# A change to a kernel

A Trainium2 kernel in raw Bass. Each change is traced through the code before it is run; then its result is given, and at the end why.

## The inputs

From the reference program:

~~~python
kernel_name = 'mk_gnn_resnorm_d2_gnn_r16_3ba587'
~~~

The reference program's inputs, by name, type and shape:

~~~text
x: float32 [625, 512]
src: int32 [20625]
dst: int32 [20625]
edge_type_2: int32 [20625]
L0_gnn_W: float32 [512, 512]
L0_gnn_b: float32 [512]
L0_gnn_gamma: float32 [512]
L0_gnn_beta: float32 [512]
L1_gnn_basis1: float32 [30, 512, 512]
L1_gnn_att1: float32 [2, 30]
L1_gnn_gate_w1: float32 [2, 512, 1]
L1_gnn_root1: float32 [512, 512]
L1_gnn_bias1: float32 [512]
L1_gnn_basis2: float32 [30, 512, 512]
L1_gnn_att2: float32 [2, 30]
L1_gnn_gate_w2: float32 [2, 512, 1]
L1_gnn_root2: float32 [512, 512]
L1_gnn_bias2: float32 [512]
~~~

## The kernel

This version passes the check below. Parts that the changes do not touch are left out, as marked.

~~~python
import itertools
from contextlib import ExitStack
import numpy as np
import concourse.bass as bass
from concourse import mybir
F32 = mybir.dt.float32
F32R = mybir.dt.float32r
F16 = mybir.dt.float16
BF16 = mybir.dt.bfloat16
U16 = mybir.dt.uint16
I32 = mybir.dt.int32
ALU = mybir.AluOpType
ACT = mybir.ActivationFunctionType
AX = mybir.AxisListType
P = 128
N = 625
D = 512
E = 20625
NB = 30
R = 2
PC = 125
NC = N // PC
KC = D // P
N2 = N + 1
HALF = ((0, 320), (320, N2 - 320))
T = -(-E // P)
G = 6
NG = T // G
SG = 3
NW = T // SG
W = 16
WIN = R * W
BW = N - 1 + W
ROWS = T // 2
V_GATE, V_BIAS1, V_B, V_GAMMA, V_BETA, NV = 0, 2 * R, 2 * R + 1, 2 * R + 2, 2 * R + 3, 2 * R + 4
assert T == NG * G and T == 2 * ROWS and G == 2 * SG
KB = 16
MB = D // KB
CH = 8
SUB = 4
JB = MB // CH
BG = P // KB
RING = 4
OH = 3 * G
KEYS = NC * WIN
PLACES = PC + PC % 2
WBLK = 6
EPS = 1e-5
WIDE = PC // 16 * 16
SWAPPED = [i ^ 1 for i in range(32)]
FAR = 1024.0
ROUNDING = 1.5 * 2.0 ** 23
def gnn_block(nc, x, src, dst, etype, W0, b0, gamma, beta,
              basis1, att1, gate1, root1, bias1, basis2, att2, gate2, root2, bias2, out):
    ctx = ExitStack()
    def sem(name):
        return ctx.enter_context(nc.semaphore(name))
    def sb(name, shape, dt, scope=ctx):
        return scope.enter_context(nc.sbuf_tensor(name, shape, dt))
    def share(*phases):
        def length(tensors):
            return sum(int(np.prod(shape[1:])) * (2 if dt in (F16, BF16, U16) else 4) for _, shape, dt in tensors)
# ... lines 63 to 74 left out
    with ctx:
# ... lines 76 to 97 left out
        B, edgeT, key, key2, base_b, beyond, vec_rows_q, hlT = (
            reg_x[n] for n in ("B", "edgeT", "key", "key2", "base_b", "beyond", "vec_rows_q", "hlT"))
# ... lines 100 to 105 left out
        xT, z, AT, dinv_b, diag, x_sum, zg = (
            reg_z[n] for n in ("xT", "z", "AT", "dinv_b", "diag", "x_sum", "zg"))
# ... lines 108 to 110 left out
        w0T, hf, root1_lo, root1_hi, root2_raw, root2_lo, root2_hi = (
            reg_q[n] for n in ("w0T", "hf", "root1_lo", "root1_hi", "root2_raw", "root2_lo", "root2_hi"))
        xs = sb("xs", [PC, NC, D], F32)
# ... lines 114 to 131 left out
        S = sb("S", [P, 2, 2, SUB, KB, R], F32)
# ... lines 133 to 140 left out
        bn = sb("bn", [P, 4, KC], F32)
        lst = sb("lst", [PC, NC, 6], F32)
        lag = sb("lag", [PC, NC, 2], F32)
        lrs = sb("lrs", [PC, NC], F32)
        lnm = sb("lnm", [PC, 2, NC], F32)
        gate = sb("gate", [PC, 2, NC, R], F32)
        psM = ctx.enter_context(nc.psum_tensor("psM", [P, 4, 512], F32))
        psE = ctx.enter_context(nc.psum_tensor("psE", [P, 2, 512], F32))
        psW = ctx.enter_context(nc.psum_tensor("psW", [P, 2, 512], F32))
# ... lines 150 to 170 left out
        vchain = sem("vchain")
# ... lines 172 to 181 left out
        z_hi, z_ready = sem("z_hi"), sem("z_ready")
        deg_ready, diag_ready = sem("deg_ready"), sem("diag_ready")
        var_ready, rstd_ready = sem("var_ready"), sem("rstd_ready")
        bn_ready, gelu_done = sem("bn_ready"), sem("gelu_done")
        bb_ready = sem("bb_ready")
        x1_ready = sem("x1_ready")
        t_hi, t_ready = sem("t_hi"), sem("t_ready")
        root_hi, root_ready = sem("root_hi"), sem("root_ready")
        x1_turned = sem("x1_turned")
        gw_ready = sem("gw_ready")
        gate1_in, gate_q_ready, gate_dots = sem("gate1_in"), sem("gate_q_ready"), sem("gate_dots")
        gate_rows_ready, gate_ready = sem("gate_rows_ready"), sem("gate_ready")
        zg_hi, zg_ready = sem("zg_hi"), sem("zg_ready")
        h_sum = sem("h_sum")
        o_ready, out_done = sem("o_ready"), sem("out_done")
        x_pe = {}
        uses, releaser = {}, []
        AHEAD_OF_ATT = 2
        def use(name, by):
            uses[name] = len(releaser)
            releaser.append(by)
# ... lines 203 to 217 left out
        NBB = -(-NC * R * NC // 4)
        BB_STEPS = [[]] + [[b for b in (2 * i, 2 * i + 1) if b < NBB] for i in range(2 * KC - 1)]
# ... lines 220 to 230 left out
        ROWS_AT = {(0, 0): 0, (1, 0): 1}
        GATE_AT = {(0, 0): 0, (1, 0): 1}
        GATED = (range(0, HALF[0][1] // PC), range(HALF[0][1] // PC, NC))
# ... lines 234 to 247 left out
        def bank(name):
            return psM[:, uses[name] % 4, :]
        def wait_full(eng, name):
            eng.wait_ge(main_full, uses[name] + 1)
        def release(ins, name, by):
            assert releaser[uses[name]] == by
            ins.then_inc(free_act if by == "act" else free_dve, 1)
        def wait_free(pe, name):
            before = uses[name] - 4
            if before >= 0:
                by = releaser[before]
                pe.wait_ge(free_act if by == "act" else free_dve, releaser[:before + 1].count(by))
        def natural(ap):
            return ap.rearrange("p (k m) -> p m k", k=2 * KB)
        def in_q(ap):
            return ap.rearrange("p (m k) -> p m k", k=2 * KB)
        def q_as_natural(ap):
            return ap.rearrange("p (m k) -> p k m", k=2 * KB)
        def as_natural(ap):
            return ap.rearrange("p (k m) -> p k m", k=2 * KB)
        def bases(q):
            first = min(BG * q, NB - BG)
            return slice(first, first + BG)
        def own(q):
            return BG * q - bases(q).start
        SUMMED = (1, 2, 3)
        AT_ORDER = (1, 0, 2, 3, 4)
        def at_sums(c):
            at = SUMMED.index(c) * BW
            return oh_key[0:PC].rearrange("p t k -> p (t k)").bitcast(U16)[:, at:at + N2]
        def wait_at(eng, c):
            if c in SUMMED:
                eng.wait_ge(at_from_sum, SUMMED.index(c) + 1)
            else:
                eng.wait_ge(at_ready, [a for a in range(NC) if a not in SUMMED].index(c) + 1)
        FIRST_IN = 23
        def turned_from(i):
            what, c = turned[i]
            n = slice(c * PC, (c + 1) * PC)
            if what == "xT":
                return xT[:, :, n], bank(turned[i])[:, 0:KC * PC].rearrange("p (k n) -> p k n", k=KC)
            return w0T[:, c, :], bank(turned[i])
        def w_block(L, kc):
            b = L * KC + kc
            return w03[:, b % WBLK] if b % WBLK < 4 else w45[:, b % WBLK - 4]
        def w_full(pp, r):
            b = pp % WBLK
            return (w03_full[:, b] if b < 4 else w45_full[:, b - 4])[:, r, 1, :]
        def w_free(eng, pp):
            if pp == WBLK - 2:
                eng.wait_ge(adj_used, T)
            elif pp == WBLK - 1:
                eng.wait_ge(root_ready, KC)
            elif pp >= WBLK:
                eng.wait_ge(main_full, uses[("Z", 0, NC - 1, R - 1)] + 1)
        TURN_AT = {0: (AHEAD_OF_ATT,), 1: (AHEAD_OF_ATT + 1, NC - 1), 2: (NC, NC + 1), 3: (NC + 2, NC + 3)}
        XW_AT = (0, 0, 0, 0, 0, 1, 1, 2, 2, 3, 5, 5, 6, 8, 9, 9, 11, 11, 12, 13, 13, 14, 14, 15, 17, 18, 18)
        PARTS_AT = (0, 0, 0, 0, 2, 2, 4, 4, 6, 6, 6, 8, 8, 10, 12, 12, 12, 14, 14, 14, 16, 16, 18, 18, 18, 18, 20)
        MERGE_AT = 13
        MORE_AT = 20
        def edge_rows(eng, a, v, arrived):
            whole = E // (2 * P)
            eng.dma_start(rows_i[0:whole, a], v[0:whole * 2 * P].rearrange("(t h e) -> t h e", h=2, e=P)) \
                .then_inc(arrived, 16)
            eng.dma_start(rows_i[whole:ROWS, a].rearrange("t h e -> t (h e)")[:, 0:E - whole * 2 * P],
                          v[whole * 2 * P:E].rearrange("(t e) -> t e", t=1)).then_inc(arrived, 16)
        block = ctx.enter_context(nc.Block())
        @block.sync
        def _(sp):
            sp.wait_ge(rows_set, 3)
            edge_rows(sp, 1, dst, dst_in)
            for p in (slice(0, WIDE), slice(WIDE, PC)):
                sp.dma_start(xs[p], x.rearrange("(c p) o -> p c o", p=PC)[p]).then_inc(x_in, 16)
            for j in range(JB):
                sp.dma_start(w0_raw[32 * j:32 * j + 32], W0.rearrange("(k c j) o -> j k c o", k=2 * KB, c=KC)[j]) \
                    .then_inc(w0_in, 16)
            def load(n):
                L, c, q = n // (CH * SUB), n // SUB % CH, n % SUB
                if n >= RING:
                    sp.wait_ge(basis_used, n - RING + 1)
                rows = (basis1, basis2)[L][bases(q)].rearrange("b (k h c j) o -> c h (b k) (j o)", k=KB, h=2, c=KC)
                sp.dma_start(ring[:, n % RING].rearrange("p j o -> p (j o)"), rows[c // 2, c % 2]) \
                    .then_inc(basis_in[n % RING], 16)
            for n in range(2 * CH * SUB):
                load(n)
                if n == RING - 1:
                    for row, vec in ((V_GATE, gate1[:, :, 0]), (V_GATE + R, gate2[:, :, 0]), (V_BIAS1, bias1.unsqueeze(0)),
                                     (V_B, b0.unsqueeze(0)), (V_GAMMA, gamma.unsqueeze(0)), (V_BETA, beta.unsqueeze(0))):
                        sp.dma_start(vec_rows[row:row + vec.shape[0], :], vec).then_inc(vec_in, 16)
            for c in range(NC):
                sp.wait_ge(o_ready, c + 1)
                for p in (slice(0, WIDE), slice(WIDE, PC)):
                    sp.dma_start(out.rearrange("(c p) o -> p c o", p=PC)[p, c], xs[p, c]).then_inc(out_done, 16)
            sp.wait_ge(out_done, 16 * 2 * NC)
        @block.gpsimd
        def _(pool):
            chained = [0]
            def link(ins):
                chained[0] += 1
                ins.then_inc(pchain, 1)
                pool.wait_ge(pchain, chained[0])
            at = E % P
            for a, value in enumerate((-1, N - 1, 0)):
                nc.gpsimd.memset(rows_i[64:ROWS, a, 1, at:], value).then_inc(rows_set, 1)
            pool.wait_ge(rows_set, 3)
            link(nc.gpsimd.memset(ident[:], 0.0))
# ... lines 354 to 377 left out
            for i, r in itertools.product(range(2), range(R)):
                nc.gpsimd.tensor_tensor(S[:, i, :, :, :, r], mask_k[:].unsqueeze(1).unsqueeze(1).broadcast_to(shape),
                                        att_s[:].rearrange("p q l r -> p l q r")[:, :, :, (i + r) % R].unsqueeze(3)
                                        .broadcast_to(shape), ALU.mult).then_inc(s_ready, 1)
            pool.wait_ge(vec_in, 16 * 6)
            nc.gpsimd.tensor_copy(in_q(vec_rows_q[:]), natural(vec_rows[:])).then_inc(vec_permuted, 1)
            def inverse_root(t, width, by=rstd_ready):
                nc.gpsimd.tensor_tensor(t, t, mhalf[0:t.shape[0], 0:width], ALU.pow).then_inc(by, 1)
            pool.wait_ge(deg_ready, 1)
# ... lines 387 to 390 left out
            nc.gpsimd.tensor_tensor(diag[:], ident[0:PC, 0:PC].unsqueeze(1).broadcast_to(shape),
                                    dinv_p[:].unsqueeze(2).broadcast_to(shape), ALU.mult).then_inc(diag_ready, 1)
            for c in range(NC):
                wait_at(pool, c)
# ... lines 395 to 401 left out
            for f in range(KC):
                pool.wait_ge(var_ready, f + 1)
                inverse_root(bn[:, 2, f:f + 1], 1)
            def root1_low(k):
                pool.wait_ge(root_hi, k + 1)
                nc.gpsimd.tensor_tensor(in_q(root1_lo[:, k]), natural(root1_raw[:, k]), in_q(root1_hi[:, k].bitcast(F32)),
                                        ALU.subtract).then_inc(root_ready, 1)
            for c in range(NC):
                pool.wait_ge(var_ready, KC + 1 + c)
                link(nc.gpsimd.tensor_tensor(lrs[:, c:c + 1], lrs[:, c:c + 1], mhalf[0:PC, 0:1], ALU.pow))
                nc.gpsimd.tensor_tensor(lnm[:, 1, c:c + 1], lnm[:, 0, c:c + 1], lrs[:, c:c + 1], ALU.mult) \
                    .then_inc(rstd_ready, 1)
                if c == 3:
                    root1_low(0)
                    root1_low(1)
            for k in range(2, KC):
                root1_low(k)
            pool.wait_ge(t_ready, NC + 2 * KC)
            for kc in range(KC):
                for j in range(JB):
# ... lines 422 to 430 left out
        def _(pe):
            last = [None]
            def mm3(o, l_hi, l_lo, r_hi, r_lo, start, stop):
                nc.tensor.matmul(o, l_hi, r_hi, start=start, stop=False)
                nc.tensor.matmul(o, l_hi, r_lo, start=False, stop=False)
                last[0] = nc.tensor.matmul(o, l_lo, r_hi, start=False, stop=stop)
            def done():
                last[0].then_inc(main_full, 1)
            def basis_part(n):
                cc, q = n // SUB, n % SUB
# ... lines 441 to 454 left out
            def basis_upto(n):
                for i in range(parts_done[0], n + 1):
                    basis_part(i)
                parts_done[0] = max(parts_done[0], n + 1)
            pe.wait_ge(consts, 4)
            def edges_turned(name, a):
                wait_free(pe, name)
                for h in range(2):
                    last[0] = nc.tensor.transpose(bank(name)[:, h:T:2], rows_f[:, a, h, :],
                                                  ident[0:ROWS, 0:ROWS])
                done()
# ... lines 466 to 476 left out
            def turn(i):
                what, c = turned[i]
                pe.wait_ge(x_in if what == "xT" else w0_in, 32 if what == "xT" else 16 * JB)
                wait_free(pe, (what, c))
                for k in range(KC):
                    if what == "xT":
                        last[0] = nc.tensor.transpose(bank(("xT", c))[:, k * PC:(k + 1) * PC],
                                                      xs[:, c, k * P:(k + 1) * P], ident[0:PC, 0:PC])
                    else:
                        last[0] = nc.tensor.transpose(bank(("w0T", c))[:, k * P:(k + 1) * P],
                                                      w0_raw[:, k, c * P:(c + 1) * P], ident[:])
                done()
            def xw_part(i):
                c, k = i // KC, i % KC
                n = slice(c * PC, (c + 1) * PC)
                pe.wait_ge(in_turned, NC + 1 + k if c == 0 else NC + KC)
                if k == 0:
                    wait_free(pe, ("xw", c))
                last[0] = nc.tensor.matmul(bank(("xw", c))[0:PC, :], xT[:, k, n], w0T[:, k], start=(k == 0), stop=(k == KC - 1))
                if k == KC - 1:
                    done()
# ... lines 498 to 512 left out
            def xw_upto(n):
                for i in range(steps_done[0], n):
                    xw_part(i)
                steps_done[0] = max(steps_done[0], n)
# ... lines 517 to 569 left out
            def counts_turned(step):
                for b in BB_STEPS[step]:
                    wait_free(pe, ("bb", b))
                    o = bank(("bb", b)).bitcast(BF16)
                    for i, q in enumerate(range(4 * b, min(4 * b + 4, NC * R * NC))):
                        d, t, s = q // (R * NC), q // NC % R, q % NC
                        last[0] = nc.tensor.transpose(o[0:PC, i * P:i * P + PC],
                                                      B[:, s, t, d * PC:(d + 1) * PC].bitcast(BF16),
                                                      ident16[0:PC, 0:PC])
                    done()
            aggregate0(0, range(2))
            pe.wait_ge(diag_ready, 1)
            for i, (c0, c1) in enumerate(((0, 4), (4, NC))):
                wait_free(pe, ("dinv", i))
                for c in range(c0, c1):
                    last[0] = nc.tensor.matmul(bank(("dinv", i))[:, (c - c0) * PC:(c - c0 + 1) * PC],
                                               ones_f[0:PC, :], diag[:, c, :], start=True, stop=True)
                done()
            basis_upto(FIRST_IN)
            for step in range(2):
                counts_turned(step)
            for f in range(1, KC):
                for h in range(2):
                    aggregate0(f, (h,))
                    counts_turned(2 * f + h)
                basis_upto((None, FIRST_IN + 2, FIRST_IN + 3, FIRST_IN + 5)[f])
            def way_back(f, c):
                pe.wait_ge(gelu_done, f + 1)
                if f == 0:
                    wait_free(pe, ("g", c))
                last[0] = nc.tensor.transpose(bank(("g", c))[0:PC, f * P:(f + 1) * P],
                                              hf[:, f, c * PC:(c + 1) * PC], ident[:])
                if f == KC - 1:
                    done()
            for f in range(KC):
                for c in range(NC - 1):
                    way_back(f, c)
            basis_upto(31)
            for f in range(KC):
                way_back(f, NC - 1)
            def x1_turns(c):
                pe.wait_ge(x1_ready, c + 1)
                if c >= 2:
                    pe.wait_ge(t_ready, c - 1)
                for k in range(KC):
                    last[0] = nc.tensor.transpose(psE[:, c % 2, k * PC:(k + 1) * PC], xs[:, c, k * P:(k + 1) * P],
                                                  ident[0:PC, 0:PC])
                last[0].then_inc(x1_turned, 1)
            def gate_rows_of(h):
                a, n = HALF[h]
                pe.wait_ge(gw_ready, 1)
                pe.wait_ge(t_ready, NC + (h + 1) * KC)
                wait_free(pe, ("gate_rows", h))
                for k in range(KC):
                    for i in range(2):
                        last[0] = nc.tensor.matmul(bank(("gate_rows", h))[0:2 * R, 0:n],
                                                   gw_hl[:, 1, k].rearrange("p i r -> p (i r)"),
                                                   h_hl[:, i, k, a:a + n], start=(k + i == 0),
                                                   stop=(k == KC - 1 and i == 1))
                done()
            def gates_turned(h):
                pe.wait_ge(gate_rows_ready, h + 1)
                wait_free(pe, ("gate", h))
                for i, d in enumerate(GATED[h]):
                    last[0] = nc.tensor.matmul(bank(("gate", h))[0:PC, R * i:R * i + R],
                                               gate_rows[:, d * PC:(d + 1) * PC], pair_sum[:], start=True, stop=True)
                done()
            def z_product(L, c, r, ks):
                hl = (hlT, h_hl)[L]
                n = slice(c * PC, (c + 1) * PC)
                if ks.start == 0:
                    wait_free(pe, ("Z", L, c, r))
                for k in ks:
                    pe.wait_ge(w_lo, R * (KC * L + k) + r + 1)
                    w = w_block(L, k)
                    mm3(bank(("Z", L, c, r))[0:PC, :], hl[:, 0, k, n], hl[:, 1, k, n], w[:, r, 0], w[:, r, 1],
                        k == 0, k == KC - 1)
                if ks.stop == KC:
                    done()
            x1_turns(0)
            basis_upto(32)
            pe.wait_ge(t_ready, 1)
            for r in range(R):
                z_product(0, 0, r, range(0, KC - 1))
            x1_turns(1)
            for r in range(R):
                z_product(0, 0, r, range(KC - 1, KC))
            basis_upto(35)
            for c in range(1, NC):
                pe.wait_ge(t_ready, c + 1)
                for r in range(R):
                    z_product(0, c, r, range(KC))
                    if r == 0 and c + 1 < NC:
                        x1_turns(c + 1)
                    basis_upto(35 + 2 * (R * (c - 1) + r + 1))
# ... lines 665 to 707 left out
        def _(act):
# ... lines 709 to 715 left out
            def link(ins):
                chained[0] += 1
                ins.then_inc(achain, 1)
                act.wait_ge(achain, chained[0])
            def w_first(pp):
                act.wait_ge(basis_used, SUB * (2 * pp + 1))
                if pp:
                    act.wait_ge(w_merged, pp)
                for r in range(R):
                    nc.scalar.activation(half[:, r, :], psW[:, 0, :], ACT.Copy, scale=mask_h[:, r:r + 1]) \
                        .then_inc(w_half, 1)
            def w_high(pp):
                w_free(act, pp)
                for r in range(R):
                    act.wait_ge(w_both, R * pp + r + 1)
                    nc.scalar.activation(w_block(pp // KC, pp % KC)[:, r, 0, :], w_full(pp, r), ACT.Copy).then_inc(w_hi, 1)
            for a, arrived in ((0, src_in), (2, etype_in)):
                act.wait_ge(arrived, 16 * 2)
                nc.scalar.activation(rows_f[:, a], rows_i[:, a], ACT.Copy).then_inc(side_rows, 1)
            wait_full(act, "dst")
            link(nc.scalar.activation(edgeT[:, 1, :], bank("dst")[:, 0:T], ACT.Copy))
# ... lines 737 to 740 left out
            for c in range(NC):
                nc.scalar.activation(B[:, c, 0, c * PC:(c + 1) * PC], ident[0:PC, 0:PC], ACT.Copy).then_inc(b_zero, 1)
            def turned_out(i):
                wait_full(act, turned[i])
                to, ps = turned_from(i)
                nc.scalar.activation(to, ps, ACT.Copy).then_inc(free_act, 1)
                act.wait_ge(free_act, releaser[:uses[turned[i]] + 1].count("act"))
                act.sem_inc(in_turned, 1)
            def xw_out(c):
                wait_full(act, ("xw", c))
                release(nc.scalar.activation(xw[:, c, :], bank(("xw", c))[0:PC, :], ACT.Copy), ("xw", c), "act")
# ... lines 752 to 766 left out
            for c in SUMMED:
                act.wait_ge(at_sum, SUMMED.index(c) + 1)
                nc.scalar.activation(AT[:, c], at_sums(c), ACT.Copy).then_inc(at_from_sum, 1)
            xw_out(4)
            wait_full(act, "vec")
# ... lines 772 to 775 left out
            for c in range(NC):
                act.wait_ge(dinv_ready, 1 if c == 0 else 2)
                nc.scalar.activation(z[:, 0, c, :], xw[:, c, :], ACT.Copy, scale=dinv_p[:, c:c + 1]).then_inc(z_hi, 1)
            for i, (c0, c1) in enumerate(((0, 4), (4, NC))):
                wait_full(act, ("dinv", i))
# ... lines 781 to 785 left out
            for f in range(KC + 1):
                if f == KC - 1:
                    act.wait_ge(gate1_in, 16 * R)
                    for r in range(R):
                        nc.scalar.activation(in_q(gate_q[:, r]), natural(gate_raw[0:PC, r]), ACT.Copy) \
                            .then_inc(gate_q_ready, 1)
                for b in [b for step in BB_STEPS[2 * f:2 * f + 2] for b in step]:
                    n = min(4, NC * R * NC - 4 * b)
                    wait_full(act, ("bb", b))
                    release(nc.scalar.activation(BB[:, 4 * b * PC:(4 * b + n) * PC].rearrange("p (b n) -> p b n", b=n),
                                                 bank(("bb", b)).bitcast(U16)[0:PC, 0:n * P]
                                                 .rearrange("p (b n) -> p b n", b=n)[:, :, 0:PC], ACT.Copy),
                            ("bb", b), "act")
                if f == 1:
                    w_high(1)
                if f == KC:
                    w_high(2)
                if f:
                    act.wait_ge(bn_ready, f)
                    nc.scalar.activation(hf[:, f - 1, :], hf[:, f - 1, :], ACT.Gelu, bias=bn[:, 1, f - 1:f],
                                         scale=bn[:, 0, f - 1:f]).then_inc(gelu_done, 1)
            w_first(3)
            def root1_high(k):
                act.wait_ge(root1_in, 16 * KC * JB)
                wait_full(act, ("g", NC - 1))
                nc.scalar.activation(in_q(root1_hi[:, k]), natural(root1_raw[:, k]), ACT.Copy).then_inc(root_hi, 1)
            def x1_out(c):
                act.wait_ge(rstd_ready, KC + 1 + c)
                nc.scalar.activation(xs[:, c, :], x_sum[:, c, :], ACT.Identity, bias=lnm[:, 1, c:c + 1],
                                     scale=lrs[:, c:c + 1]).then_inc(x1_ready, 1)
            def x1_hi(c):
                act.wait_ge(x1_turned, c + 1)
                nc.scalar.activation(hlT[:, 0, :, c * PC:(c + 1) * PC],
                                     psE[:, c % 2, 0:KC * PC].rearrange("p (k n) -> p k n", k=KC),
                                     ACT.Copy).then_inc(t_hi, 1)
            act.wait_ge(free_act, releaser[:uses[("bb", NBB - 1)] + 1].count("act"))
            nc.scalar.activation(gate[:, 1, 0], mhalf[0:PC, 0:R], ACT.Sigmoid)
            x1_out(0)
            x1_hi(0)
            x1_out(1)
            w_high(3)
            def rows_out(h):
                a, n = HALF[h]
                wait_full(act, ("gate_rows", h))
                link(nc.scalar.activation(gate_rows[:, a:a + n], bank(("gate_rows", h))[0:2 * R, 0:n], ACT.Copy))
                act.sem_inc(free_act, 1)
                act.sem_inc(gate_rows_ready, 1)
            def gates_of(h):
                wait_full(act, ("gate", h))
                d = slice(GATED[h].start, GATED[h].stop)
                link(nc.scalar.activation(gate[:, 1, d].rearrange("p c r -> p (c r)"),
                                          bank(("gate", h))[0:PC, 0:R * len(GATED[h])], ACT.Sigmoid))
                act.sem_inc(free_act, 1)
                act.sem_inc(gate_ready, 1)
            def z_scaled(L, c, r):
                wait_full(act, ("Z", L, c, r))
                nc.scalar.activation(zg[:, 0, c, r, :], bank(("Z", L, c, r))[0:PC, :], ACT.Copy,
                                     scale=gate[:, L, c, r:r + 1]).then_inc(zg_hi, 1)
            x1_hi(1)
            x1_out(2)
# ... lines 846 to 873 left out
            for h, (a, n) in enumerate(HALF):
                n = min(n, N - a)
                for f in range(KC):
                    i = KC * h + f
                    act.wait_ge(h_sum, i + 1)
                    nc.scalar.activation(h_hl[:, 0, f, a:a + n], h_full[:, 1, f, a:a + n], ACT.Relu).then_inc(t_hi, 1)
                    if i == 2:
                        w_high(6)
# ... lines 882 to 884 left out
            for c in range(NC):
                for r in range(R):
                    if (c, r) in ROWS_AT:
                        rows_out(ROWS_AT[c, r])
                    if (c, r) == (0, 0):
                        gates_of(0)
                    z_scaled(1, c, r)
                    if (c, r) == (1, 0):
                        gates_of(1)
                if c == 1:
                    act.wait_ge(root2_in, 16 * KC * JB)
                    nc.scalar.activation(root2_hi[:], root2_raw[:], ACT.Copy).then_inc(root_hi, 1)
        @block.vector
        def _(dve):
            chained = [0]
            def link(ins):
                chained[0] += 1
                ins.then_inc(vchain, 1)
                dve.wait_ge(vchain, chained[0])
            v = nc.vector
            dve.wait_ge(consts, 4)
            v.tensor_copy(ident16[:], ident[:]).then_inc(ident_in, 1)
# ... lines 907 to 919 left out
            for i, op in enumerate((ALU.min, ALU.max)):
                last = v.tensor_reduce(mm[:, i, :], rows_f[:, 1], AX.X, op)
            last.then_inc(minmax_ready, 1)
            wait_full(dve, "minmax")
            for i, op in enumerate((ALU.min, ALU.max)):
# ... lines 925 to 951 left out
            link(v.scalar_tensor_tensor(out=key_pairs[:], in0=key[:].unsqueeze(2).broadcast_to(shape), scalar=FAR,
                                        in1=key2[:].unsqueeze(2).broadcast_to(shape), op0=ALU.mult, op1=ALU.add))
            def w_merge(pp):
                w_merge_first(pp)
                w_merge_rest(pp)
            def w_merge_first(pp):
                dve.wait_ge(w_half, R * (pp + 1))
                dve.wait_ge(basis_used, SUB * (2 * pp + 2))
                w_free(dve, pp)
                to, first, second = w_full(pp, 0), half[:, 0, :], psW[:, 1, :]
                if pp < KC:
                    to, first, second = in_q(to), natural(first), natural(second)
                v.scalar_tensor_tensor(out=to, in0=second, scalar=mask_h[:, 1:2], in1=first,
                                       op0=ALU.mult, op1=ALU.add).then_inc(w_both, 1)
            def w_merge_rest(pp):
                link(v.scalar_tensor_tensor(out=half[:, 1, :], in0=psW[:, 1, :], scalar=mask_h[:, 0:1],
                                            in1=half[:, 1, :], op0=ALU.mult, op1=ALU.add))
                to, swapped = w_full(pp, 1), half[:, 1, :]
                if pp < KC:
                    to, swapped = in_q(to), natural(swapped)
                link(v.stream_shuffle(to, swapped, SWAPPED))
                dve.sem_inc(w_both, 1)
                dve.sem_inc(w_merged, 1)
            def w_low(pp):
                for r in range(R):
                    dve.wait_ge(w_hi, R * pp + r + 1)
                    upper, lower = (w_block(pp // KC, pp % KC)[:, r, i, :] for i in range(2))
                    v.tensor_tensor(lower, w_full(pp, r), upper.bitcast(F32), ALU.subtract).then_inc(w_lo, 1)
            def window_at(w):
                return nc.values_load(base_i[0:1, w:w + 1], engines=[mybir.EngineType.DVE], min_val=0, max_val=N - 1)
            def add_window(w, at):
                g, h = w // 2, w % 2
                if h == 0:
                    dve.wait_ge(adj_used, G * (g + 1))
                if w:
                    dve.wait_ge(win_added, w)
                to = B[:, :, :, bass.ds(at, W)]
                v.tensor_tensor(to, to, psE[0:PC, g % 2, h * KEYS:(h + 1) * KEYS]
                                .rearrange("p (c t w) -> p c t w", c=NC, t=R), ALU.add).then_inc(win_added, 1)
            def one_hots(out, pairs, first, n, width):
                pair = iota_f[:, 0:width].rearrange("p (k i) -> p k i", i=2)
                shape = [P, n, width // 2, 2]
                return v.tensor_tensor(out, pair.unsqueeze(1).broadcast_to(shape),
                                       pairs[:, first:first + n].unsqueeze(2).broadcast_to(shape), ALU.is_equal)
# ... lines 996 to 1025 left out
            with dve.If(more > 0):
                ROUND = 9
# ... lines 1028 to 1030 left out
                with dve.Fori(0, more) as r:
# ... lines 1032 to 1046 left out
                    with dve.Fori(0, T) as t:
                        dve.wait_ge(round_step, (r + 1) * ROUND + 1)
                        v.tensor_scalar(oh_src[:, 0, 0:P], iota_f[:, 0:P], edgeT[:, 0, bass.ds(t, 1)], None, ALU.is_equal)
                        v.tensor_scalar(oh_key[:, 0, :], iota_f[:, 0:KEYS], key[:, bass.ds(t, 1)], None,
                                        ALU.is_equal).then_inc(gen_ready, 1)
                        at = nc.values_load(tile_i[0:1, bass.ds(t, 1)], engines=[mybir.EngineType.DVE], min_val=0,
                                            max_val=N - 1)
                        to = B[:, :, :, bass.ds(at, W)]
                        dve.wait_ge(gen_used, r * T + t + 1)
                        v.tensor_tensor(to, to, psE[0:PC, 0, 0:NC * WIN]
                                        .rearrange("p (c t w) -> p c t w", c=NC, t=R), ALU.add).then_inc(gen_added, 1)
                        dve.wait_ge(gen_added, r * T + t + 1)
            def counts_of(c):
                sums = at_sums(c) if c in SUMMED else AT[:, c]
                v.tensor_tensor(sums, B[:, c, 0, 0:N2], B[:, c, 1, 0:N2], ALU.add) \
                    .then_inc(at_sum if c in SUMMED else at_ready, 1)
            for c in (1, 2, 0, 3, 4):
                counts_of(c)
            w_merge(1)
            wait_full(dve, "deg")
            link(v.tensor_copy(deg[:], bank("deg")[0:PC, 0:2 * NC:2]))
            dve.sem_inc(free_dve, 1)
            dve.sem_inc(deg_ready, 1)
            for c in range(NC):
                dve.wait_ge(dinv_ready, 1 if c == 0 else 2)
                dve.wait_ge(z_hi, c + 1)
                v.scalar_tensor_tensor(out=z[:, 1, c, :], in0=xw[:, c, :], scalar=dinv_p[:, c:c + 1],
                                       in1=z[:, 0, c, :].bitcast(F32), op0=ALU.mult, op1=ALU.subtract) \
                    .then_inc(z_ready, 1)
            dve.wait_ge(dinv_b_ready, 2)
            def bn_finish(f):
                e = slice(f, f + 1)
                dve.wait_ge(rstd_ready, f + 1)
                link(v.tensor_tensor(bn[:, 0, e], bn[:, 2, e], vecT[:, f, V_GAMMA:V_GAMMA + 1], ALU.mult))
                link(v.tensor_tensor(bn[:, 3, e], bn[:, 3, e], bn[:, 0, e], ALU.mult))
                v.tensor_tensor(bn[:, 1, e], bn[:, 3, e], vecT[:, f, V_BETA:V_BETA + 1], ALU.add).then_inc(bn_ready, 1)
            for f in range(KC):
                e = slice(f, f + 1)
                for h, (a, n) in enumerate(HALF):
                    n = min(n, N - a)
                    wait_full(dve, ("agg0", f, h))
                    link(v.tensor_tensor(hf[:, f, a:a + n], bank(("agg0", f, h))[:, 0:n], dinv_b[:, a:a + n], ALU.mult))
                    dve.sem_inc(free_dve, 1)
                    last = v.bn_stats(bst[:, f, h, :], hf[:, f, a:a + n])
                    if h == 0 and f:
                        bn_finish(f - 1)
                link(last)
                link(v.bn_aggr(bag[:, f, :], bst[:, f].rearrange("p h s -> p (h s)")))
                v.tensor_scalar(bn[:, 2, e], bag[:, f, 1:2], EPS, None, ALU.add).then_inc(var_ready, 1)
                if f == 0:
                    dve.wait_ge(vec_ready, 1)
                link(v.tensor_tensor(bn[:, 3, e], bag[:, f, 0:1], vecT[:, f, V_B:V_B + 1], ALU.add))
                link(v.tensor_tensor(bn[:, 3, e], vecT[:, f, V_B:V_B + 1], bn[:, 3, e], ALU.subtract))
                if f < 2:
                    w_low(f)
                if f == 2:
                    w_merge(2)
            bn_finish(KC - 1)
            def statistics(c, full):
                link(v.bn_stats(lst[:, c, :], full))
                link(v.bn_aggr(lag[:, c, :], lst[:, c, :]))
            def variance(c):
                v.tensor_scalar(lrs[:, c:c + 1], lag[:, c, 1:2], EPS, None, ALU.add).then_inc(var_ready, 1)
            def normalise(c, full, ready):
                dve.wait_ge(rstd_ready, KC + NC + 1 + c)
                v.tensor_scalar(xs[:, c, :], full, lag[:, c, 0:1], lrs[:, c:c + 1], ALU.subtract, ALU.mult) \
                    .then_inc(ready, 1)
            def residual_sum(c):
                wait_full(dve, ("g", c))
                link(v.scalar_tensor_tensor(out=in_q(x_sum[:, c, :]), in0=natural(xs[:, c, :]), scalar=2.0,
                                            in1=in_q(bank(("g", c))[0:PC, :]), op0=ALU.mult, op1=ALU.add))
                dve.sem_inc(free_dve, 1)
            def x1_lo(c):
                dve.wait_ge(t_hi, c + 1)
                n = slice(c * PC, (c + 1) * PC)
                v.tensor_tensor(hlT[:, 1, :, n], psE[:, c % 2, 0:KC * PC].rearrange("p (k n) -> p k n", k=KC),
                                hlT[:, 0, :, n].bitcast(F32), ALU.subtract).then_inc(t_ready, 1)
            def spread_of(c, ahead=None):
                v.bn_stats(lst[:, c, :], x_sum[:, c, :]).then_inc(vchain, 1)
                chained[0] += 1
                known = chained[0]
                if ahead is not None:
                    ahead()
                dve.wait_ge(vchain, known)
                link(v.bn_aggr(lag[:, c, :], lst[:, c, :]))
                v.tensor_scalar(lnm[:, 0, c:c + 1], lag[:, c, 0:1], -1.0, None, ALU.mult)
                variance(c)
            def gates_dotted(c):
                dve.wait_ge(x1_ready, c + 1)
                for r in range(R):
                    link(v.scalar_tensor_tensor(out=products[0:PC], in0=xs[:, c, :], scalar=1.0, in1=gate_q[:, r],
                                                op0=ALU.mult, op1=ALU.mult, accum_out=gate[:, 0, c, r:r + 1]))
                    dve.sem_inc(gate_dots, 1)
            def z_part(L, c, r):
                dve.wait_ge(zg_hi, (L * NC + c) * R + r + 1)
                link(v.scalar_tensor_tensor(out=zg[:, 1, c, r, :], in0=bank(("Z", L, c, r))[0:PC, :],
                                            scalar=gate[:, L, c, r:r + 1], in1=zg[:, 0, c, r, :].bitcast(F32),
                                            op0=ALU.mult, op1=ALU.subtract))
                dve.sem_inc(free_dve, 1)
                dve.sem_inc(zg_ready, 1)
            w_low(2)
            residual_sum(0)
            spread_of(0, lambda: residual_sum(1))
            spread_of(1, lambda: residual_sum(2))
            dve.wait_ge(free_act, releaser[:uses[("bb", NBB - 1)] + 1].count("act"))
            v.memset(hlT[:, :, :, N:N2].bitcast(F32), 0.0)
            w_merge_first(3)
            x1_lo(0)
            w_merge_rest(3)
            residual_sum(3)
            w_low(3)
            residual_sum(4)
            x1_lo(1)
            spread_of(2)
            dve.wait_ge(gate_q_ready, R)
            gates_dotted(0)
            gw = vecT[:, :, V_GATE:V_GATE + 2 * R].rearrange("p k (l r) -> p l k r", l=2)
            link(v.tensor_copy(gw_hl[:, :, :, 0], gw))
            v.tensor_tensor(gw_hl[:, :, :, 1], gw, gw_hl[:, :, :, 0].bitcast(F32), ALU.subtract).then_inc(gw_ready, 1)
            for c in range(NC):
                dve.wait_ge(gate_ready, c + 1)
                dve.wait_ge(x1_ready, min(c + 2, NC))
                for r in range(R):
                    z_part(0, c, r)
# ... lines 1171 to 1188 left out
            for h, (a, n) in enumerate(HALF):
                n = min(n, N - a)
                for f in range(KC):
# ... lines 1192 to 1198 left out
                    dve.sem_inc(h_sum, 1)
                    dve.wait_ge(t_hi, NC + i + 1)
                    v.scalar_tensor_tensor(out=h_hl[:, 1, f, a:a + n], in0=t, scalar=0.0,
                                           in1=h_hl[:, 0, f, a:a + n].bitcast(F32), op0=ALU.max, op1=ALU.subtract) \
                        .then_inc(t_ready, 1)
                    if i == 1:
                        w_merge(6)
# ... lines 1206 to 1233 left out
_INS = ["x", "src", "dst", "edge_type_2", "L0_gnn_W", "L0_gnn_b", "L0_gnn_gamma", "L0_gnn_beta",
        "L1_gnn_basis1", "L1_gnn_att1", "L1_gnn_gate_w1", "L1_gnn_root1", "L1_gnn_bias1",
        "L1_gnn_basis2", "L1_gnn_att2", "L1_gnn_gate_w2", "L1_gnn_root2", "L1_gnn_bias2"]
def kernel(**inputs):
# ... lines 1238 to 1241 left out
    for name in _INS:
        a = np.ascontiguousarray(inputs[name])
        arrays[f"in_{name}_dram"] = a
        args.append(nc.dram_tensor(f"in_{name}_dram", a.shape, mybir.dt.from_np(a.dtype), kind="ExternalInput").ap())
    out = nc.dram_tensor("out_0_dram", (N, D), F32, kind="ExternalOutput").ap()
# ... lines 1247 to 1250 left out
~~~

## The check

Each version is built for the chip and then run in the instruction-level simulator with its race detector on. The run must end, and the outputs must be finite and agree with the reference within bounds. A version can fail by a data race, a semaphore race, a deadlock, NaN or inf, wrong values, a read of memory that it has not written, or a refusal by the build. The simulator fills memory that was never written with NaN and refuses most reads of bytes that still belong to an earlier tile.

## Change 1, to the kernel above

~~~diff
--- before.py
+++ after.py
@@ -188,6 +188,7 @@
         t_hi, t_ready = sem("t_hi"), sem("t_ready")
         root_hi, root_ready = sem("root_hi"), sem("root_ready")
         x1_turned = sem("x1_turned")
+        first_hi, first_lo = sem("first_hi"), sem("first_lo")
         gw_ready = sem("gw_ready")
         gate1_in, gate_q_ready, gate_dots = sem("gate1_in"), sem("gate_q_ready"), sem("gate_dots")
         gate_rows_ready, gate_ready = sem("gate_rows_ready"), sem("gate_ready")
@@ -281,6 +282,8 @@
             else:
                 eng.wait_ge(at_ready, [a for a in range(NC) if a not in SUMMED].index(c) + 1)
         FIRST_IN = 23
+        GELU_FIRST = 2 * PC
+        HALF_K = KC // 2
         def turned_from(i):
             what, c = turned[i]
             n = slice(c * PC, (c + 1) * PC)
@@ -336,8 +339,8 @@
                         sp.dma_start(vec_rows[row:row + vec.shape[0], :], vec).then_inc(vec_in, 16)
             for c in range(NC):
                 sp.wait_ge(o_ready, c + 1)
-                for p in (slice(0, WIDE), slice(WIDE, PC)):
-                    sp.dma_start(out.rearrange("(c p) o -> p c o", p=PC)[p, c], xs[p, c]).then_inc(out_done, 16)
+                p = slice(0, WIDE)
+                sp.dma_start(out.rearrange("(c p) o -> p c o", p=PC)[p, c], xs[p, c]).then_inc(out_done, 16)
             sp.wait_ge(out_done, 16 * 2 * NC)
         @block.gpsimd
         def _(pool):
@@ -408,6 +411,9 @@
                                         ALU.subtract).then_inc(root_ready, 1)
             for c in range(NC):
                 pool.wait_ge(var_ready, KC + 1 + c)
+                if c == 0:
+                    inverse_root(lrs[:, 0:1], 1)
+                    continue
                 link(nc.gpsimd.tensor_tensor(lrs[:, c:c + 1], lrs[:, c:c + 1], mhalf[0:PC, 0:1], ALU.pow))
                 nc.gpsimd.tensor_tensor(lnm[:, 1, c:c + 1], lnm[:, 0, c:c + 1], lrs[:, c:c + 1], ALU.mult) \
                     .then_inc(rstd_ready, 1)
@@ -594,7 +600,7 @@
                     counts_turned(2 * f + h)
                 basis_upto((None, FIRST_IN + 2, FIRST_IN + 3, FIRST_IN + 5)[f])
             def way_back(f, c):
-                pe.wait_ge(gelu_done, f + 1)
+                pe.wait_ge(gelu_done, f + 1 + (f == KC - 1 and (c + 1) * PC > GELU_FIRST))
                 if f == 0:
                     wait_free(pe, ("g", c))
                 last[0] = nc.tensor.transpose(bank(("g", c))[0:PC, f * P:(f + 1) * P],
@@ -648,9 +654,11 @@
                     done()
             x1_turns(0)
             basis_upto(32)
+            pe.wait_ge(first_lo, 1)
+            z_product(0, 0, 0, range(0, HALF_K))
             pe.wait_ge(t_ready, 1)
-            for r in range(R):
-                z_product(0, 0, r, range(0, KC - 1))
+            z_product(0, 0, 0, range(HALF_K, KC - 1))
+            z_product(0, 0, 1, range(0, KC - 1))
             x1_turns(1)
             for r in range(R):
                 z_product(0, 0, r, range(KC - 1, KC))
@@ -802,8 +810,9 @@
                     w_high(2)
                 if f:
                     act.wait_ge(bn_ready, f)
-                    nc.scalar.activation(hf[:, f - 1, :], hf[:, f - 1, :], ACT.Gelu, bias=bn[:, 1, f - 1:f],
-                                         scale=bn[:, 0, f - 1:f]).then_inc(gelu_done, 1)
+                    for n in ((slice(0, GELU_FIRST), slice(GELU_FIRST, N)) if f == KC else (slice(0, N),)):
+                        nc.scalar.activation(hf[:, f - 1, n], hf[:, f - 1, n], ACT.Gelu, bias=bn[:, 1, f - 1:f],
+                                             scale=bn[:, 0, f - 1:f]).then_inc(gelu_done, 1)
             w_first(3)
             def root1_high(k):
                 act.wait_ge(root1_in, 16 * KC * JB)
@@ -820,8 +829,11 @@
                                      ACT.Copy).then_inc(t_hi, 1)
             act.wait_ge(free_act, releaser[:uses[("bb", NBB - 1)] + 1].count("act"))
             nc.scalar.activation(gate[:, 1, 0], mhalf[0:PC, 0:R], ACT.Sigmoid)
-            x1_out(0)
-            x1_hi(0)
+            act.wait_ge(x1_turned, 1)
+            for k, ready in ((slice(0, HALF_K), first_hi), (slice(HALF_K, KC), t_hi)):
+                nc.scalar.activation(hlT[:, 0, k, 0:PC],
+                                     psE[:, 0, k.start * PC:k.stop * PC].rearrange("p (k n) -> p k n", k=HALF_K),
+                                     ACT.Copy).then_inc(ready, 1)
             x1_out(1)
             w_high(3)
             def rows_out(h):
@@ -894,6 +906,10 @@
                 if c == 1:
                     act.wait_ge(root2_in, 16 * KC * JB)
                     nc.scalar.activation(root2_hi[:], root2_raw[:], ACT.Copy).then_inc(root_hi, 1)
+            for c in range(NC):
+                p = slice(WIDE, PC)
+                act.wait_ge(o_ready, c + 1)
+                act.dma_start(out.rearrange("(c p) o -> p c o", p=PC)[p, c], xs[p, c]).then_inc(out_done, 16)
         @block.vector
         def _(dve):
             chained = [0]
@@ -964,16 +980,20 @@
                 v.scalar_tensor_tensor(out=to, in0=second, scalar=mask_h[:, 1:2], in1=first,
                                        op0=ALU.mult, op1=ALU.add).then_inc(w_both, 1)
             def w_merge_rest(pp):
+                w_merge_second(pp)
+                w_merge_swap(pp)
+            def w_merge_second(pp):
                 link(v.scalar_tensor_tensor(out=half[:, 1, :], in0=psW[:, 1, :], scalar=mask_h[:, 0:1],
                                             in1=half[:, 1, :], op0=ALU.mult, op1=ALU.add))
+            def w_merge_swap(pp):
                 to, swapped = w_full(pp, 1), half[:, 1, :]
                 if pp < KC:
                     to, swapped = in_q(to), natural(swapped)
                 link(v.stream_shuffle(to, swapped, SWAPPED))
                 dve.sem_inc(w_both, 1)
                 dve.sem_inc(w_merged, 1)
-            def w_low(pp):
-                for r in range(R):
+            def w_low(pp, types=range(R)):
+                for r in types:
                     dve.wait_ge(w_hi, R * pp + r + 1)
                     upper, lower = (w_block(pp // KC, pp % KC)[:, r, i, :] for i in range(2))
                     v.tensor_tensor(lower, w_full(pp, r), upper.bitcast(F32), ALU.subtract).then_inc(w_lo, 1)
@@ -1062,11 +1082,13 @@
                     .then_inc(at_sum if c in SUMMED else at_ready, 1)
             for c in (1, 2, 0, 3, 4):
                 counts_of(c)
-            w_merge(1)
+            w_merge_first(1)
+            w_merge_second(1)
             wait_full(dve, "deg")
             link(v.tensor_copy(deg[:], bank("deg")[0:PC, 0:2 * NC:2]))
             dve.sem_inc(free_dve, 1)
             dve.sem_inc(deg_ready, 1)
+            w_merge_swap(1)
             for c in range(NC):
                 dve.wait_ge(dinv_ready, 1 if c == 0 else 2)
                 dve.wait_ge(z_hi, c + 1)
@@ -1144,17 +1166,38 @@
                                             op0=ALU.mult, op1=ALU.subtract))
                 dve.sem_inc(free_dve, 1)
                 dve.sem_inc(zg_ready, 1)
-            w_low(2)
+            def statistics_begun(c):
+                v.bn_stats(lst[:, c, :], x_sum[:, c, :]).then_inc(vchain, 1)
+                chained[0] += 1
+                return chained[0]
+            def spread_ended(c, known):
+                dve.wait_ge(vchain, known)
+                link(v.bn_aggr(lag[:, c, :], lst[:, c, :]))
+                if c:
+                    v.tensor_scalar(lnm[:, 0, c:c + 1], lag[:, c, 0:1], -1.0, None, ALU.mult)
+                variance(c)
+            w_low(2, (0,))
             residual_sum(0)
-            spread_of(0, lambda: residual_sum(1))
-            spread_of(1, lambda: residual_sum(2))
+            known0 = statistics_begun(0)
+            residual_sum(1)
+            spread_ended(0, known0)
+            known1 = statistics_begun(1)
+            dve.wait_ge(rstd_ready, KC + 1)
+            v.tensor_scalar(xs[:, 0, :], x_sum[:, 0, :], lag[:, 0, 0:1], lrs[:, 0:1], ALU.subtract, ALU.mult) \
+                .then_inc(x1_ready, 1)
+            w_low(2, (1,))
+            spread_ended(1, known1)
             dve.wait_ge(free_act, releaser[:uses[("bb", NBB - 1)] + 1].count("act"))
             v.memset(hlT[:, :, :, N:N2].bitcast(F32), 0.0)
-            w_merge_first(3)
-            x1_lo(0)
-            w_merge_rest(3)
+            for k, upper, lower in ((slice(0, HALF_K), (first_hi, 1), first_lo), (slice(HALF_K, KC), (t_hi, 1), t_ready)):
+                dve.wait_ge(*upper)
+                v.tensor_tensor(hlT[:, 1, k, 0:PC],
+                                psE[:, 0, k.start * PC:k.stop * PC].rearrange("p (k n) -> p k n", k=HALF_K),
+                                hlT[:, 0, k, 0:PC].bitcast(F32), ALU.subtract).then_inc(lower, 1)
+            w_merge(3)
+            residual_sum(2)
+            w_low(3)
             residual_sum(3)
-            w_low(3)
             residual_sum(4)
             x1_lo(1)
             spread_of(2)
~~~

### Trace

1. The hunks in order.
- New semaphores `first_hi`, `first_lo`; constants `GELU_FIRST` = 250 and `HALF_K` = 2.
- SP stores only partitions 0..111 of each output chunk. ACT stores 112..124 at its end. Both add to `out_done`.
- Pool, c = 0: only `lrs[:, 0:1]`, with `rstd_ready`; `lnm[:, 1, 0]` is dropped.
- `way_back` has a new `gelu_done` threshold; the last Gelu is split in two.
- PE starts `z_product(0, 0, 0, range(0, 2))` after `first_lo`.
- ACT drops `x1_out(0)` and `x1_hi(0)`. It copies `psE[:, 0, 0:250]` and then `psE[:, 0, 250:500]` into `hlT`.
- DVE: `w_merge_rest` and `w_low` are split, merge 1 straddles "deg", DVE writes `xs[:, 0, :]`, the low parts go by halves, and `residual_sum(2)` moves.

2. Output stores. SP issues 5 DMAs and ACT 5, each adding 16, so the total is 160. `sp.wait_ge(out_done, 16 * 2 * NC)` asks for 160, which only all ten increments can reach. Partitions 0..111 and 112..124 are disjoint and cover 125. ACT waits for `o_ready` after its last computation, so DVE's final chunks are not held by it. DMA issue from ACT is legal. No fault here.

3. Pool, c = 0. The four batch-norm roots bring `rstd_ready` to 4, and this one to 5. DVE waits `rstd_ready, KC + 1` = 5. c = 1 gives 6, which is what `x1_out(1)` waits for. `normalise` still starts at KC + NC + 1 = 10. Does a printed line still read `lnm[:, 1, 0]`? `x1_out` is the printed reader and starts now at c = 1; `normalise` uses `lag` and `lrs`. The `continue` skips only c = 0, and `root1_low` is at c = 3. The counts hold.

4. Gelu. For f = 1..3 there is one increment each (1, 2, 3). At f = 4 columns 0..249 give 4 and 250..624 give 5. `way_back(3, 0)` ends at column 125 and `way_back(3, 1)` at 250: neither exceeds 250, so both wait for 4. c = 2 ends at 375 and waits for 5, as do c = 3 and 4. Each transpose reads only finished columns while ACT works on others. `root1_high` waits for `("g", NC - 1)`, after every transpose, so reuse of the region stays behind `hf`. Closed.

5. Merge 1 around "deg". `w_merge_second(1)` links `half[:, 1, :]`; the deg copy touches neither it nor the destination; then comes `w_merge_swap(1)`. Could PE need `w_merged` = 2 before "deg" is full? `basis_part` and the loop that uses `PARTS_AT` are left out. The printed `basis_upto(FIRST_IN)`, through part 23, comes after the dinv matmuls. ACT's `w_high(1)` is at f == 1, after "deg" work. No printed wait makes a cycle.

6. DVE statistics. `residual_sum(0)` is linked, `statistics_begun(0)` records known0, and `residual_sum(1)` links the next count. `spread_ended(0, known0)` waits, links `bn_aggr`, and `variance(0)` raises `var_ready` to 5. `statistics_begun(1)` reads `x_sum[:, 1]`, already linked. DVE then waits for `rstd_ready` 5, which Pool gives from `var_ready` 5: no cycle. The tensor_scalar reads `x_sum[:, 0]`, linked `lag` and Pool's `lrs`; (x − mean)·rstd equals the removed Identity form, in the same q order. Its target `xs[:, 0]` was last read by the linked `residual_sum(0)`, and the earlier PE turns lie behind `("g", 0)`. `spread_ended(1, known1)` waits for its own count.

7. `x1_ready` now has two incrementers. Can ACT's `x1_out(1)` satisfy PE's wait for 1? ACT first executes `act.wait_ge(x1_turned, 1)`, and PE raises that only after `pe.wait_ge(x1_ready, 1)` in `x1_turns(0)`. DVE's increment must therefore be first, and value 2 takes both. No semaphore race.

8. Weights. `w_low(2, (0,))` and `(1,)` bring `w_lo` to 5 and 6 in order; `w_low(3)` brings 7 and 8. `z_product` k = 0, 1 with r = 0 needs 1 and 3; k = 2 needs 5 and 6; k = 3 needs 7 and 8. `w_merge(3)` needs `w_half` 8 from `w_first(3)` and `basis_used` 32 from `basis_upto(31)`, both issued before the turns. `w_high(3)` follows `x1_out(1)`, whose `var_ready` 6 is raised by DVE before the halves. The residual order remains 0, 1, 2, 3, 4, so `free_dve` counts keep their meaning. No deadlock.

9. `hlT` and the first products. The first two k blocks have high by `first_hi` and low by `first_lo`; PE waits for `first_lo`. Block 2 waits for `t_ready` 1. `mm3` starts at k == 0 only, and `range(2, 3)` skips `wait_free`, so the accumulation continues. `x1_turns(2)` rewrites `psE[:, 0]` behind `t_ready` 1, after both DVE reads and, through `first_hi` and `t_hi`, both ACT reads. Values and write ordering hold.

10. What holds the bank itself? `psE` is `[P, 2, 512]` in F32, so `psE[:, 0, :]` is 2048 bytes, exactly one bank. ACT issues two copies back to back: the first reads bytes 0..999 and raises `first_hi`; the second reads 1000..1999 and raises `t_hi`. DVE's first trip waits only for `(first_hi, 1)`, then reads bytes 0..999 of that bank. ACT's second copy has no wait between it and the first and is in flight at just that moment. Both span partitions 0..127, all four quadrants.

11. Does another wait separate them? Before the DVE read stand `rstd_ready` 5, `w_hi`, `free_act` and `first_hi` 1; none follows ACT's second copy. Nothing in ACT's second copy waits for `first_lo`. Disjoint columns do not help: the Trainium skill's PSUM page says that ACT and DVE accesses to one bank and quadrant at once collide, two reads included, with an error and mostly wrong data. The removed form had one ACT copy, and `x1_lo(0)` waited for `t_hi` 1, which ordered the pair. DVE's second trip waits for `t_hi` 1 and is ordered; only the first trip is exposed.

12. Weighing. Counts, values and waits elsewhere close in print, except the omitted basis schedule. The remaining fault is the unordered ACT and DVE pair on bank `psE[:, 0]`. It is read against read, so the forecast depends on the race detector counting such a bank conflict. By the chip's rule it is one, and the overlap is likely because `first_hi` releases DVE as ACT's second copy begins. The forecast is a PSUM bank conflict there.

Verdict before the run: it fails with a data race (chance of passing: 42 in 100).

### Result

The version failed with a data race.

~~~text
PsumBankConflict: PSUM bank conflict (core 0): DVE READ(psE) and the earlier Activation READ(psE) both use PSUM bank 4, partitions 0-31, and nothing orders them: the earlier instruction is Activation instruction #77 and engine DVE is only synchronized with Activation instructions through #76.
Prior Instruction I-2354 : ACT Activation out=[dt.float32r@hlT_set+1252:[[5008, 128], [626, 2], [1, 125]]] in=[dt.float32@psE_set+250:[[1024, 128], [1, 250]], 0, 1, 0] func=ActivationFunctionType.Copy  update:S[t_hi]++1
Current Instruction I-3842 : DVE TensorTensor wait:S[first_hi]>=1 out=[dt.float32r@hlT_set+2504:[[5008, 128], [626, 2], [1, 125]]] in=[dt.float32@psE_set:[[1024, 128], [1, 250]], dt.float32@hlT_set:[[5008, 128], [626, 2], [1, 125]]] op=AluOpType.subtract  update:S[first_lo]++1
~~~

## Trying a fix

Step 10 found it: PSUM bank 4 is `psE[:, 0, :]`. Activation #77 is the second copy, at element 250, raising `t_hi`; the DVE subtract waits only for `first_hi` 1, hence ordered through #76. A repair can put `t_hi` 1 before the first subtract; delaying ACT until `first_lo` would lengthen its chain.

~~~diff
--- before.py
+++ after.py
@@ -1190,4 +1190,5 @@
             dve.wait_ge(free_act, releaser[:uses[("bb", NBB - 1)] + 1].count("act"))
             v.memset(hlT[:, :, :, N:N2].bitcast(F32), 0.0)
+            dve.wait_ge(t_hi, 1)
             for k, upper, lower in ((slice(0, HALF_K), (first_hi, 1), first_lo), (slice(HALF_K, KC), (t_hi, 1), t_ready)):
                 dve.wait_ge(*upper)
~~~

Both ACT copies now finish before DVE touches `psE[:, 0]`, and ACT's next use of `psE` is bank 1. ACT waits only for `x1_turned` 1 before these copies, and DVE has already raised `x1_ready`, so no cycle arises. No count changes, and PE still starts its first two blocks on `first_lo`. The remaining risk is a second fault behind left-out lines, such as the basis schedule around the moved merges and `residual_sum(2)`. Chance of passing: 85 in 100.

The patched version passed the check.

The pass confirms that the wait on `t_hi` orders the reported pair and brings no deadlock in the simulator; the patched version was not run on a chip. It cures the fault: the order added is what two readers of one bank need. Given up is the overlap of ACT's second copy with DVE's first subtract, which leaves the `first_hi` wait redundant; PE can still start on `first_lo` ahead of DVE's second subtract.

## Why change 1 failed

The deciding rule is in the Trainium skill's PSUM page: two engines in one bank and 32-partition quadrant at once collide, reads included, whatever the columns. Before the change, one ACT copy raised `t_hi`, and `x1_lo(0)` waited for it.

A chip would be harmed where the two overlap: the page measured PSUM_COLLISION with status 1004 and mostly wrong data for colliding reads. This kernel on a chip: not run.

The trace in hindsight. The forecast was right; steps 10 and 11 decided it and hold. The doubt in step 12, whether the detector counts two reads as a bank conflict, is settled by the message: it does. Recounted: 2 blocks of 125 columns are 250 fp32, 1000 bytes; `w_lo` reaches 5 and 6, then 7 and 8; `out_done` reaches 10 × 16 = 160. Step 5 rested partly on left-out lines for the basis schedule; the patched version leaves that schedule as the change made it, and it passed.

To carry over. When one PSUM evacuation is split into pieces with a semaphore each, so that a second engine can start on the first piece, check by bank and quadrant, not by columns, whether any later piece of the first engine lies in the same bank and quadrant with nothing ordering it against the second engine.
